# A change to a kernel

A Trainium2 kernel in raw Bass. Each change is traced through the code before it is run; then its result is given, and at the end why.

## The inputs

The reference program's inputs, by name, type and shape:

~~~text
x: float32 [64, 128, 512]
ctx_2048: float32 [64, 128, 512]
mask_BxS2_bk0: bool [64, 128]
L0_ffn_G: float32 [512, 8]
L0_ffn_gate_w: float32 [8, 64, 512]
L0_ffn_up_w: float32 [8, 64, 512]
L0_ffn_down_w: float32 [8, 512, 64]
L0_ffn_lora_A: float32 [8, 16, 512]
L0_ffn_lora_B: float32 [8, 512, 16]
~~~

## The kernel

This version passes the check below. Parts that the changes do not touch are left out, as marked.

~~~python
from contextlib import ExitStack
import numpy as np
import concourse.bass as bass
from concourse import mybir
F32 = mybir.dt.float32
F32R = mybir.dt.float32r
BF16 = mybir.dt.bfloat16
I32 = mybir.dt.int32
U32 = mybir.dt.uint32
U8 = mybir.dt.uint8
ALU = mybir.AluOpType
ACT = mybir.ActivationFunctionType
AX = mybir.AxisListType
B, S, D = 64, 128, 512
P = 128
KD = D // P
E, FE, R = 8, 64, 16
TOK = B * S
EPS = 1e-5
BIG = 1e30
SCALE = 1.0 / np.sqrt(float(D))
TB = 4
NB = B // TB
# ... lines 24 to 29 left out
XW, SHIFT, RSTD, W1, ROW1, W2, ROW2, TOKEN = 520, 512, 513, 514, 515, 516, 517, 518
ZW = D + XW
# ... lines 32 to 55 left out
RX, RC, RE = 11, 6, 16
assert RC % 2 == 0
CG, CT = D, D + E
CW = CT + KD * (S + E)
RO, RS = 9, 12
RI = RO + RS
IDENT, BEFORE, BASE, ROW0, LAST0, IOTA, NEXT, PART, SIGN, LOW, IDS, STRIPS, PACK = np.cumsum(
    [0, P, P, 2 * E, 2 * E, 2 * E, E, SEG, 1, 1, 1, TB, 2 * E]).tolist()
NCONST = PACK + len(GROUPS)
def xattn_moe(nc, x, cc, mask, wg, dn, g, consts, out):
    with ExitStack() as stack:
        def sb_of(held, name, shape, dt=F32):
            return held.enter_context(nc.sbuf_tensor(name, [P] + shape, dt))
        def sb(name, shape, dt=F32):
# ... lines 70 to 74 left out
        bank0, bank1, bank2, bank3 = (bank(f"bank{i}") for i in range(4))
        rd_ps = [stack.enter_context(nc.psum_tensor(f"rd{i}", [P, 1024], F32)) for i in range(2)]
        RD, RG = 256, 768
        xT_ps, sc_ps, pT_ps, rt_ps = bank0, bank1, bank2, bank3
# ... lines 79 to 85 left out
        g_strip, g_parts = sb("g_strip", [KD, GP]), sb("g_parts", [S])
        const_sb = sb("const_sb", [NCONST])
        ident = const_sb[:, IDENT:IDENT + P]
        before, after, ones, tile_of = sb("before", [P], BF16), sb("after", [P], BF16), sb("ones", [P], BF16), sb("tile_of", [B], BF16)
        base = sb("base", [2 * E], BF16)
        nhalf = sb("nhalf", [2, TB])
        pad, zeros = sb("pad", [ZW]), sb("zeros", [S])
# ... lines 93 to 99 left out
        counts, filled, n_blocks = sb("counts", [2, E], I32), sb("filled", [2, E], I32), sb("n_blocks", [2, E], I32)
        left_i, total127, filled128 = sb("left_i", [2, E], I32), sb("total127", [2, E]), sb("filled128", [2, E])
# ... lines 102 to 105 left out
        lanes, skip = sb("lanes", [2, COVER - KA], BF16), sb("skip", [2, COVER - KA], I32)
        expert, table, first_row = sb("expert", [2]), sb("table", [4]), sb("first_row", [2, NQ], I32)
        packed = sb("packed", [2, len(GROUPS)], I32)
        with ExitStack() as sweep:
            dn_hi = sb_of(sweep, "dn_hi", [2, D])
            x_sb = sb_of(sweep, "x_sb", [RX, D + E])
            cc_sb = sb_of(sweep, "cc_sb", [RC, CW])
            mask_sb, any_sb = sb_of(sweep, "mask_sb", [S], U8), sb_of(sweep, "any_sb", [1])
            bias, valid = sb_of(sweep, "bias", [S + E], BF16), sb_of(sweep, "valid", [B])
# ... lines 115 to 118 left out
            std1 = sb_of(sweep, "std1", [2, TB])
            xn, xnT = sb_of(sweep, "xn", [2, D]), sb_of(sweep, "xnT", [2, KD, P])
            masked, rowmin = sb_of(sweep, "masked", [2, S]), sb_of(sweep, "rowmin", [2, 1])
            prob, rowsum, rinv = sb_of(sweep, "prob", [2, S]), sb_of(sweep, "rowsum", [2, 1]), sb_of(sweep, "rinv", [2, 1])
            pT = sb_of(sweep, "pT", [2, S])
            xe = sb_of(sweep, "xe", [RE, XW])
# ... lines 125 to 135 left out
        x_loaded = [sem(f"x_loaded{i}") for i in range(RX)]
# ... lines 137 to 143 left out
        xT_done, xnT_ready, scores_done = map(sem, ("xT_done", "xnT_ready", "scores_done"))
# ... lines 145 to 148 left out
        strips_done, strips_ready, prod_done, prod_ready, part_ready = map(
            sem, ("strips_done", "strips_ready", "prod_done", "prod_ready", "part_ready"))
# ... lines 151 to 153 left out
        lsum_ready, linv_ready, count_done, place_ready, row_ready, token_ready, weight_ready = map(
            sem, ("lsum_ready", "linv_ready", "count_done", "place_ready", "row_ready", "token_ready", "weight_ready"))
        x1_scattered = [sem(f"x1_scattered{i}") for i in range(RE // TB)]
# ... lines 157 to 166 left out
        def dn_part(i):
            return (dn_a, dn_b)[i % 2][:, i // 2, 0:D]
# ... lines 169 to 177 left out
        def in_sweep(t, stage):
            return 0 <= t - stage < B
# ... lines 180 to 187 left out
        def _(sp):
            def load_x(n):
                if n >= RX:
                    sp.wait_ge(x1_ready, n - RX + 1)
                sp.dma_start(x_sb[:, n % RX, 0:D], x[n]).then_inc(x_loaded[n % RX], 16)
# ... lines 193 to 213 left out
            for n in range(5, B):
# ... lines 215 to 221 left out
                if n % 6 == 4 and (n - 10) // 6 in range(E):
# ... lines 223 to 225 left out
                    sp.dma_start(x1_rows[at:at + P, :], pad[:, D:ZW]).then_inc(padded[0], 16)
# ... lines 227 to 229 left out
            def load_block(q):
                k, at = divmod(q, NQ)
# ... lines 232 to 234 left out
                if k == 0:
                    sp.dma_start(rows_of(q)[:, D:ZW], x1_rows[bass.ds(first, P), :]).then_inc(row_loaded[q % RI], 16)
                else:
                    sp.dma_start(rows_of(q), z_rows[bass.ds(first, P), :]).then_inc(row_loaded[q % RI], 16)
            def scattered(batches):
                for i in range(RE // TB):
                    sp.wait_ge(x1_scattered[i], all_left(batches, i, RE // TB) * TB)
# ... lines 242 to 247 left out
            for q in range(2 * NQ):
# ... lines 249 to 253 left out
                if q == KA:
                    sp.wait_ge(tabT_ready, 2)
                    scattered(NB)
# ... lines 257 to 264 left out
        def _(pe):
# ... lines 266 to 272 left out
            def by_feature(n, k, width):
                at = CT + k * (S + E)
                return cc_sb[:, n % RC, at:at + width]
            def scores(n):
                pe.wait_ge(xnT_ready, n + 1)
                pe.wait_ge(cc_loaded[n % RC], 16 * (n // RC + 1))
                if n >= 1:
                    pe.wait_ge(masked_ready, n)
                    pe.wait_ge(part_ready, n)
# ... lines 282 to 284 left out
                pe.matmul(sc_ps[:, 0:S + E], tile_of[:, n:n + 1].broadcast_to([P, S]), bias[:], start=True, stop=False)
                for k in range(KD):
                    if k == KD // 2 and n >= 1:
                        turn_prob(n - 1)
                    mm = pe.matmul(sc_ps[:, 0:S + E], xnT[:, n % 2, k, :], by_feature(n, k, S + E), start=False, stop=(k == KD - 1))
                mm.then_inc(scores_done, 1)
            def strips_by_g(i):
# ... lines 292 to 297 left out
                for k in range(0, KD, 2):
                    for j in range(4):
                        mm = pe.matmul(rd_ps[0][j * GP:(j + 1) * GP, STRIP:STRIP + S], g_strip[:, k + j % 2, :], by_feature(2 * i + j // 2, k + j % 2, S),
                                       start=(k == 0), stop=(k == KD - 2))
                mm.then_inc(strips_done, 1)
            def context_by_g(i):
                pe.wait_ge(strips_ready, i + 1)
                pe.matmul(rd_ps[0][:, PROD:PROD + 2 * E], g_parts[:], const_sb[:, STRIPS:STRIPS + 2 * E], start=True, stop=True).then_inc(prod_done, 1)
# ... lines 306 to 311 left out
            def turn_prob(n):
# ... lines 313 to 315 left out
                pe.transpose(pT_ps[:, 0:S], prob[:, n % 2, :], ident).then_inc(pT_done, 1)
# ... lines 317 to 350 left out
            def turn_table(i):
                (lo, hi), (first, last) = blocks_of(i), groups_of(i)
                pe.wait_ge(table_ready, 2 * i + 2)
                for k in range(4):
                    what = const_sb[:, PACK + first:PACK + last] if k < 2 else ident[:, lo:hi]
# ... lines 356 to 367 left out
            for t in range(SWEEP):
                if in_sweep(t, 1):
# ... lines 370 to 374 left out
                if in_sweep(t, 2) and t % 2 == 0:
                    context_by_g((t - 2) // 2)
                if in_sweep(t, 0):
                    turn_x(t)
                if in_sweep(t, 2):
                    readout(t - 2)
                if in_sweep(t, 1) and t % 2 == 1:
                    strips_by_g((t - 1) // 2)
                if in_sweep(t, 7) and (t - 7) % TB == 0:
# ... lines 384 to 400 left out
            def expert_at(q):
                k, at = divmod(q, NQ)
# ... lines 403 to 422 left out
            def down(q, at):
# ... lines 424 to 428 left out
                pe.matmul(y_ps[j][:], ggT_a[:, j, :], a_flat[:, bass.ds(at, D)], start=True, stop=False)
                pe.matmul(y_ps[j][:], ggT_b[:, j, :], b_flat[:, bass.ds(at, D)], start=False, stop=True).then_inc(y_done, 1)
# ... lines 431 to 433 left out
            for t in range(TICKS):
                turn, into, gated, back = (in_tick(t, i) for i in range(4))
                if t == 1:
                    pe.wait_ge(part_ready, B)
# ... lines 438 to 451 left out
                if t == RANKED:
                    rank(NB - 1)
                if t == SHARED:
                    total(NB)
# ... lines 456 to 462 left out
        def _(act):
            def keep_xT(n):
                act.wait_ge(xT_done, n + 1)
                if n >= 2:
                    act.wait_ge(scores_done, n - 1)
                act.copy(xnT[:, n % 2, :, :], xT_ps[:].rearrange("p (k s) -> p k s", k=KD)).then_inc(xnT_ready, 1)
            def keep_pT(n):
# ... lines 470 to 472 left out
                act.activation(pT[:, n % 2, :], pT_ps[:, 0:S], ACT.Copy, scale=valid[:, n:n + 1]).then_inc(pT_ready, 1)
            def keep_strips(i):
# ... lines 475 to 477 left out
                act.copy(g_parts[:], rd_ps[0][:, STRIP:STRIP + S]).then_inc(strips_ready, 1)
            def keep_prod(i):
                slot = 2 * i % RC
                act.wait_ge(prod_done, i + 1)
                act.copy(cc_sb[:, slot:slot + 2, CG:CT], rd_ps[0][:, PROD:PROD + 2 * E].rearrange("p (n e) -> p n e", n=2)).then_inc(prod_ready, 1)
            def normalise_x(n):
                m, b = divmod(n, TB)
                if m < 2:
                    act.wait_ge(early_step, 5 * early_group(n) + 5)
                else:
                    act.wait_ge(x_norm_ready, 2 * (m - 1))
                if n >= 2:
                    act.wait_ge(xT_done, n - 1)
                act.activation(xn[:, n % 2, :], x_sb[:, n % RX, 0:D], ACT.Identity, scale=norm[:, m % 2, 0, b, 1:2],
                               bias=norm[:, m % 2, 0, b, 0:1]).then_inc(xn_ready, 1)
            def down_hi(i):
                act.wait_ge(dn_loaded, 16 * (i + 1))
                if i >= 2:
                    act.wait_ge(dn_ready, i - 1)
                act.activation(dn_hi[:, i % 2, :].bitcast(F32R), dn_part(i).bitcast(F32), ACT.Copy, scale=const_sb[:, SIGN:SIGN + 1]).then_inc(dn_hi_ready, 1)
            def down_left(i):
                act.wait_ge(dn_hi_ready, i + 1)
                act.activation(dn_part(i).bitcast(F32), dn_part(i).bitcast(F32), ACT.Copy, scale=const_sb[:, LOW:LOW + 1]).then_inc(dn_low_left, 1)
            def softmax_exp(n):
                act.wait_ge(masked_ready, n + 1)
                if n >= 2:
                    act.wait_ge(pT_done, n - 1)
# ... lines 505 to 510 stand in the diff
                act.activation(lexp[:], lexp[:], ACT.Exp).then_inc(lexp_ready, 1)
            act.dma_start(mask_sb[0:B, :], mask).then_inc(mask_loaded, 16)
            act.dma_start(const_sb[:], consts).then_inc(const_loaded, 16)
            act.dma_start(g_sb[:], g).then_inc(g_loaded, 16)
            act.wait_ge(const_loaded, 16)
            act.copy(tile_of[:], ident[:, 0:B]).then_inc(before_ready, 1)
            act.copy(before[:], const_sb[:, BEFORE:BEFORE + P]).then_inc(before_ready, 1)
            act.copy(base[:], const_sb[:, BASE:BASE + 2 * E]).then_inc(before_ready, 1)
            normalise_x(0)
            act.wait_ge(valid_done, 1)
            act.copy(valid[:], rt_ps[:, 0:B]).then_inc(valid_ready, 1)
            act.wait_ge(valid_ready, 1)
            for t in range(SWEEP):
                if in_sweep(t, 2) and t % 2 == 0:
# ... lines 525 to 530 stand in the diff
                    down_hi(SUMS_AT.index(t + 2))
                if t in SUMS_AT:
                    down_left(SUMS_AT.index(t))
                if in_sweep(t, 0):
                    keep_xT(t)
                if in_sweep(t, 1):
                    softmax_exp(t - 1)
                if in_sweep(t, -1):
                    normalise_x(t + 1)
                if in_sweep(t, 8) and (t - 8) % TB == 0:
                    router_exp((t - 8) // TB)
            def normalise(q):
                row = rows_of(q)
                act.wait_ge(row_loaded[q % RI], 16 * (q // RI + 1))
                act.activation(row[:, 0:D], row[:, D:2 * D], ACT.Identity, scale=row[:, D + RSTD:D + RSTD + 1],
                               bias=row[:, D + SHIFT:D + SHIFT + 1]).then_inc(h_ready, 1)
            def keep_hT(q):
                act.wait_ge(hT_done, q + 1)
                if q >= 2:
                    act.wait_ge(gu_done, q - 1)
                act.copy(hT[:, q % 2, :, :], hT_ps[q % 2][:].rearrange("p (k s) -> p k s", k=KD)).then_inc(hT_ready, 1)
            def half_tanh(q):
                act.wait_ge(gu_done, q + 1)
                if q >= 2:
                    act.wait_ge(t1_ready, q - 1)
                act.activation(th[:, q % 2, :], gu_ps[q % 2][:, 0:FE], ACT.Tanh, scale=0.5).then_inc(th_ready, 1)
            def gated_hi(q):
                act.wait_ge(ggT_done, q + 1)
                if q >= 2:
                    act.wait_ge(y_done, q - 1)
                act.copy(ggT_a[0:KG, q % 2, :], gT_ps[0:KG, 0:P]).then_inc(hi_ready, 1)
            normalise(0)
            normalise(1)
            for t in range(TICKS):
# ... lines 565 to 573 left out
                if t == SHARED - 1:
                    router_exp(NB - 1)
        @block.vector
        def _(dve):
            def early_stats(n):
                dve.wait_ge(x_loaded[n % RX], 16 * (n // RX + 1))
                if n >= 2:
                    dve.wait_ge(mv1_ready, n - 1)
                dve.bn_stats(st1[:, n % 2, :], x_sb[:, n % RX, 0:D]).then_inc(st1_done, 1)
# ... lines 583 to 585 left out
            def stats_x(n):
                m, b = divmod(n, TB)
                dve.wait_ge(x_loaded[n % RX], 16 * (n // RX + 1))
                if m >= 4 and b == 0:
                    dve.wait_ge(moment, MOMENTS * (m - 3))
                dve.bn_stats(stats[:, (m - 1) % 2, 0, b, :], x_sb[:, n % RX, 0:D]).then_inc(x_stats, 1)
            def kinds(j):
                return slice(0 if j + 1 < NB else 1, 2)
            def moment_sums(j):
                of = stats[:, j % 2, kinds(j), :, :]
                if j + 1 < NB:
# ... lines 597 to 600 left out
                else:
                    dve.wait_ge(norm_step, 3 * (j - 1))
                    dve.wait_ge(x_norm_ready, 2 * min(j - 1, NB - 2))
                dve.tensor_tensor(apart[:, kinds(j), :], of[:, :, :, 1], of[:, :, :, 4], ALU.subtract).then_inc(moment, 1)
                dve.tensor_tensor(means[:, kinds(j), :], of[:, :, :, 1], of[:, :, :, 4], ALU.add).then_inc(moment, 1)
                dve.tensor_tensor(sums[:, kinds(j), :], of[:, :, :, 2], of[:, :, :, 5], ALU.add).then_inc(moment, 1)
            def moment_square(j):
                dve.wait_ge(moment, MOMENTS * (j - 1) + 1)
                dve.scalar_tensor_tensor(out=apart[:, kinds(j), :], in0=apart[:, kinds(j), :], scalar=D / 4.0, in1=apart[:, kinds(j), :],
                                         op0=ALU.mult, op1=ALU.mult).then_inc(moment, 1)
            def moment_add(j):
                dve.wait_ge(moment, MOMENTS * (j - 1) + 4)
                dve.tensor_tensor(sums[:, kinds(j), :], sums[:, kinds(j), :], apart[:, kinds(j), :], ALU.add).then_inc(moment, 1)
            def moment_var(j):
                dve.wait_ge(moment, MOMENTS * (j - 1) + 5)
                dve.tensor_scalar(var[:, kinds(j), :], sums[:, kinds(j), :], 1.0 / D, EPS, ALU.mult, ALU.add).then_inc(moment, 1)
            def x_norm(m):
                dve.wait_ge(x_scale_ready, m - 1)
                dve.wait_ge(moment, MOMENTS * (m - 1))
                dve.wait_ge(part_ready, TB * (m - 1))
                dve.scalar_tensor_tensor(out=norm[:, m % 2, 0, :, 0], in0=means[:, 0, :], scalar=-0.5, in1=norm[:, m % 2, 0, :, 1],
                                         op0=ALU.mult, op1=ALU.mult).then_inc(x_norm_ready, 1)
                dve.tensor_tensor(std1[:, m % 2, :], var[:, 0, :], norm[:, m % 2, 0, :, 1], ALU.mult).then_inc(x_norm_ready, 1)
            def mask_rows():
                dve.wait_ge(mask_loaded, 16)
                dve.tensor_reduce(any_sb[0:B, :], mask_sb[0:B, :], AX.X, ALU.max).then_inc(any_ready, 1)
                dve.memset(bias[:], 0.0).then_inc(bias_ready, 1)
                dve.wait_ge(any_ready, 1)
                dve.wait_ge(bias_ready, 1)
# ... lines 630 to 642 stand in the diff
                    dve.wait_ge(x1_ready, n - 1)
                dve.reciprocal(rinv[:, n % 2, :], rowsum[:, n % 2, :]).then_inc(rinv_ready, 1)
            def add_readout(n):
                m, b = divmod(n, TB)
                dve.wait_ge(rinv_ready, n + 1)
                dve.wait_ge(readout_done, n + 1)
                if n >= RE and b == 0:
                    slots = RE // TB
                    dve.wait_ge(x1_scattered[m % slots], 16 * TB * (m // slots))
                dve.wait_ge(part_ready, n + 1)
                dve.scalar_tensor_tensor(out=xe[:, n % RE, 0:D + E], in0=rd_ps[n % 2][:, RD:RG + E], scalar=rinv[:, n % 2, :], in1=x_sb[:, n % RX, :],
                                         op0=ALU.mult, op1=ALU.add).then_inc(x1_ready, 1)
            def stats_x1(n):
                m, b = divmod(n, TB)
                dve.wait_ge(x1_ready, n + 1)
                if m >= 2 and b == 0:
                    dve.wait_ge(moment, MOMENTS * (m - 1))
                dve.bn_stats(stats[:, (m + 1) % 2, 1, b, :], xe[:, n % RE, 0:D]).then_inc(x1_stats, 1)
            def slots_of(m):
                at = TB * m % RE
                return slice(at, at + TB)
            def best(n):
                m, b = divmod(n, TB)
                dve.wait_ge(x1_ready, n + 1)
                if m >= 2 and b == 0:
                    dve.wait_ge(gap_step, 2 * (m - 1))
                dve.max(top[:, m % 2, b, :], xe[:, n % RE, D:D + E]).then_inc(top_ready, 1)
            def which_best(n):
                m, b = divmod(n, TB)
# ... lines 672 to 674 left out
                dve.max_index(which[:, m % 2, b, :], top[:, m % 2, b, :], xe[:, n % RE, D:D + E]).then_inc(which_ready, 1)
# ... lines 676 to 684 left out
            def choose_hot(m):
# ... lines 686 to 688 left out
                dve.tensor_tensor(hot[:, m % 2, :, :].rearrange("p b (k e) -> p b k e", k=2),
                                  pair[:].rearrange("p b (k o) -> p b k o", o=1).broadcast_to([P, TB, 2, E]),
                                  const_sb[:, IOTA:IOTA + E].rearrange("p (b k e) -> p b k e", b=1, k=1).broadcast_to([P, TB, 2, E]),
                                  ALU.is_equal).then_inc(hot_ready, 1)
            def locate_place(m):
                counted = rt_ps[:, 0:TB * 2 * E]
                dve.wait_ge(count_done, m + 1)
                dve.wait_ge(hot_ready, m + 1)
                if m >= 1:
                    dve.wait_ge(row_ready, m)
                dve.tensor_tensor(place[:].rearrange("p b k e -> p (b k e)"), counted, hot[:, m % 2, :, :].rearrange("p b f -> p (b f)"),
                                  ALU.mult).then_inc(place_ready, 1)
            def locate_row(m):
                dve.wait_ge(place_ready, m + 1)
                with nc.allow_low_precision(reason="one row number and zeros, exact in float32"):
                    dve.tensor_reduce(xe[:, slots_of(m), ROW1:ROW2 + 1:2].bitcast(I32), place[:], AX.X, ALU.add).then_inc(row_ready, 1)
            def weigh_sum(m):
                dve.wait_ge(lexp_ready, m + 1)
                dve.tensor_reduce(lsum[:], lexp[:, :, 0:E], AX.X, ALU.add).then_inc(lsum_ready, 1)
            def weigh_inverse(m):
                dve.wait_ge(lsum_ready, m + 1)
                dve.reciprocal(linv[:], lsum[:]).then_inc(linv_ready, 1)
            def weigh_row(m):
                own = slots_of(m)
                dve.wait_ge(linv_ready, m + 1)
# ... lines 714 to 721 stand in the diff
                dve.wait_ge(mean_ready, 1)
                dve.tensor_tensor(g_strip[:, :, 0:E], g_sb[:], g_mean[:].rearrange("p (k e) -> p k e", k=1).broadcast_to([P, KD, E]), ALU.subtract).then_inc(g_centred, 1)
            EARLY = 4
            q_here = const_sb[:, PART:PART + 1]
            def per_pass(at, n):
                return const_sb[:, at:at + 2 * n].rearrange("p (k e) -> p k e", k=2)
            def tally():
                return rt_ps[:, 0:2 * E].rearrange("p (k e) -> p k e", k=2)
            def early_counts():
                dve.wait_ge(tab_set, 5)
                dve.wait_ge(total_done, 1)
                dve.tensor_tensor(counts[:], tally(), per_pass(ROW0, E), ALU.subtract).then_inc(tab_step, 1)
            def early_filled():
                dve.wait_ge(tab_step, 1)
                dve.tensor_scalar(filled[:], counts[:], 7, None, ALU.logical_shift_right).then_inc(tab_step, 1)
            def early_scan():
                dve.wait_ge(tab_step, 2)
                dve.tensor_scalar(scan[0][:, :, Z:Z + E], filled[:], 1.0, None, ALU.mult).then_inc(tab_step, 1)
                dve.tensor_scalar(filled128[:], filled[:], -float(P), None, ALU.mult).then_inc(tab_step, 1)
            def late_counts():
                dve.wait_ge(total_done, 2)
                dve.tensor_tensor(total127[:], tally(), per_pass(LAST0, E), ALU.subtract).then_inc(tab_step, 1)
            def late_left():
                dve.wait_ge(tab_step, 17)
                dve.tensor_tensor(left_i[:], total127[:], filled128[:], ALU.add).then_inc(tab_step, 1)
# ... lines 747 to 749 left out
            def late_count():
                dve.wait_ge(tab_step, 19)
                dve.tensor_scalar(n_left[:], n_blocks[:], 1.0, None, ALU.mult).then_inc(tab_step, 1)
            def late_sums():
                dve.wait_ge(tab_step, 39)
                dve.tensor_reduce(expert[:], picked[:], AX.X, ALU.add).then_inc(tab_step, 1)
                dve.tensor_reduce(jumps[:], jump[:], AX.X, ALU.add).then_inc(tab_step, 1)
            def overlap_sums():
                dve.wait_ge(over_step, 4)
                dve.tensor_reduce(over[:], jump[:], AX.X, ALU.add).then_inc(over_step, 1)
            def sum_step(done, i, n):
                have, to, step = scan[i % 2], scan[1 - i % 2], 1 << i
                dve.wait_ge(tab_step, done + i)
                dve.tensor_tensor(to[:, :, Z:Z + n], have[:, :, Z:Z + n], have[:, :, Z - step:Z - step + n], ALU.add).then_inc(tab_step, 1)
            def place_blocks(done, n):
                dve.wait_ge(tab_step, done)
                dve.tensor_scalar(past[:, :, 0:n], scan[1][:, :, Z:Z + n], q_here, None, ALU.is_le).then_inc(tab_step, 1)
                dve.tensor_scalar(row_at[:, :, 0:n + 1], scan[1][:, :, Z - 1:Z + n], q_here, -float(P), ALU.subtract, ALU.mult).then_inc(tab_step, 1)
            def place_starts(done, n):
                dve.wait_ge(tab_step, done + 2)
                dve.tensor_tensor(row_at[:, :, 0:n + 1], row_at[:, :, 0:n + 1], starts[:, :, 0:n + 1], ALU.add).then_inc(tab_step, 1)
            def jump_blocks(done, n):
                dve.wait_ge(tab_step, done)
                dve.tensor_tensor(jump[:, :, 0:n], row_at[:, :, 1:n + 1], row_at[:, :, 0:n], ALU.subtract).then_inc(tab_step, 1)
                dve.tensor_tensor(picked[:, :, 0:n], past[:, :, 0:n],
                                  const_sb[:, NEXT:NEXT + n].rearrange("p (k e) -> p k e", k=1).broadcast_to([P, 2, n]), ALU.mult).then_inc(tab_step, 1)
            def jump_past(done, n):
                dve.wait_ge(tab_step, done + 2)
                dve.tensor_tensor(jump[:, :, 0:n], jump[:, :, 0:n], past[:, :, 0:n], ALU.mult).then_inc(tab_step, 1)
                dve.tensor_reduce(expert[:], picked[:, :, 0:n], AX.X, ALU.add).then_inc(tab_step, 1)
            def jump_sums(done, n):
                dve.wait_ge(tab_step, done + 4)
                dve.tensor_reduce(jumps[:], jump[:, :, 0:n], AX.X, ALU.add).then_inc(tab_step, 1)
            def set_table(done):
                dve.wait_ge(tab_step, done)
                dve.tensor_tensor(jumps[:], jumps[:], row_at[:, :, 0], ALU.add).then_inc(tab_step, 1)
                dve.tensor_scalar(table[:, 0:2], expert[:], 1.0, None, ALU.mult).then_inc(table_ready, 1)
            def set_rows(done):
                dve.wait_ge(tab_step, done + 1)
                dve.tensor_scalar(table[:, 2:4], jumps[:], float(NOWHERE), None, ALU.min).then_inc(table_ready, 1)
            def keep_skip():
                dve.wait_ge(lanes_done, 1)
                dve.tensor_scalar(skip[:].rearrange("p k q -> p (k q)"), rt_ps[:, OVER:OVER + 2 * (COVER - KA)], q_here, float(ROWS),
                                  ALU.is_gt, ALU.mult).then_inc(skip_ready, 1)
            def keep_table(i):
                (lo, hi), (first, last) = blocks_of(i), groups_of(i)
                at = TABLES[i] + 2 * (last - first)
                dve.wait_ge(tabT_done, i + 1)
                dve.tensor_copy(packed[KEPT:KEPT + 1, :, first:last], rt_ps[KEPT:KEPT + 1, TABLES[i]:at].rearrange("p (k g) -> p k g", k=2))
                dve.tensor_copy(first_row[KEPT:KEPT + 1, :, lo:hi],
                                rt_ps[KEPT:KEPT + 1, at:at + 2 * (hi - lo)].rearrange("p (k q) -> p k q", k=2)).then_inc(tabT_ready, 1)
            dve.memset(zeros[:], 0.0)
            dve.memset(g_strip[:, :, E:GP], 0.0).then_inc(g_centred, 1)
            dve.memset(scan[0][:], 0.0).then_inc(tab_set, 1)
            dve.memset(scan[1][:], 0.0).then_inc(tab_set, 1)
            dve.memset(starts[:], float(NOWHERE)).then_inc(tab_set, 1)
            dve.memset(bounds[:], 0.0).then_inc(tab_set, 1)
            early_stats(0)
            early_mean(0)
            early_stats(1)
            early_mean(1)
            mask_rows()
            for n in (2, 3):
                early_stats(n)
                early_mean(n)
# ... lines 815 to 821 stand in the diff
                if in_sweep(t, 3):
                    which_best(t - 3)
                if j is not None:
                    moment_sums(j)
                if in_sweep(t, 2):
                    row_weights(t - 2)
                if j is not None:
                    moment_square(j)
                if in_sweep(t, 6) and (t - 6) % TB == 0:
                    choose_pair((t - 6) // TB)
                if j is not None:
                    moment_add(j)
                if in_sweep(t, 8) and (t - 8) % TB == 0:
# ... lines 835 to 841 stand in the diff
                    early_counts()
                if t == TALLY + 2:
                    sum_step(EARLY, 0, E)
                if t == TALLY + 3:
                    place_blocks(EARLY + 3, E)
                if t == TALLY + 4:
                    jump_past(EARLY + 6, E)
                if t == TALLY + 5:
                    set_rows(EARLY + 11)
                if in_sweep(t, 6) and (t - 6) % TB == 0:
                    choose_hot((t - 6) // TB)
                if j is not None:
                    moment_var(j)
                if in_sweep(t, 8) and (t - 8) % TB == 0:
                    locate_row((t - 8) // TB)
                if in_sweep(t, 9) and (t - 9) % TB == 0:
                    weigh_row((t - 9) // TB)
                if t == 1:
                    centre_g()
                if t >= 3:
                    for n in read_ahead(t):
                        stats_x(n)
                else:
                    for n in read_ahead(t)[0:1]:
                        early_stats(n)
# ... lines 867 to 874 left out
                if in_sweep(t, 2):
# ... lines 876 to 894 left out
                if in_sweep(t, 2):
                    best(t - 2)
                if t % TB == 2 and t // TB + 1 in range(2, NB):
                    x_norm(t // TB + 1)
                if in_sweep(t, 8) and (t - 8) % TB == 0:
# ... lines 900 to 904 left out
            choose_pair(NB - 1)
            moment_sums(NB)
            choose_hot(NB - 1)
            moment_square(NB)
            moment_add(NB)
            moment_var(NB)
# ... lines 911 to 914 left out
            def gated(q):
# ... lines 916 to 919 left out
                dve.scalar_tensor_tensor(out=halves(t1[:, j, :])[:, 0:3:2, :], in0=halves(th[:, j, :]), scalar=1.0, in1=halves(gu_ps[j][:, 0:FE]),
                                         op0=ALU.add, op1=ALU.mult).then_inc(t1_ready, 1)
# ... lines 922 to 924 left out
                dve.tensor_tensor(gg[:, j, :].rearrange("p (i c) -> p i c", i=2), t1[:, j, :].rearrange("p (i c) -> p i c", i=2),
                                  twice(gu_ps[j][:, FE:GU]), ALU.mult).then_inc(gg_ready, 1)
# ... lines 927 to 932 left out
                dve.tensor_copy(ggT_a[KG:P, q % 2, :], ggT_a[0:Q, q % 2, :].bitcast(F32))
                dve.tensor_copy(ggT_b[KG:P, q % 2, :], ggT_a[2 * Q:KG, q % 2, :].bitcast(F32)).then_inc(again, 1)
            def add_expert(q):
                (k, at), row = divmod(q, NQ), rows_of(q)
                weight, to = D + (W1, W2)[k], D + (ROW2, TOKEN)[k]
                dve.wait_ge(y_done, q + 1)
                if KA <= at < COVER:
                    dve.wait_ge(skip_ready, 1)
                    place_at = row[:, to:to + 1].bitcast(I32)
                    dve.tensor_tensor(place_at, place_at, skip[:, k, at - KA:at - KA + 1], ALU.add)
                dve.scalar_tensor_tensor(out=row[:, D:2 * D], in0=y_ps[q % 2][:], scalar=row[:, weight:weight + 1], in1=row[:, D:2 * D],
                                         op0=ALU.mult, op1=ALU.add).then_inc(z_ready, 1)
            dve.memset(t1[:, :, Q:2 * Q], 2.0)
            for t in range(TICKS):
                into, part, back = (in_tick(t, i) for i in (1, 2, 3))
                if into is not None:
                    gated(into)
                if part is not None:
                    gated_lo(part)
                    gated_again(part)
                if back is not None:
                    add_expert(back)
                if t == RANKED + 1:
                    locate_place(NB - 1)
# ... lines 957 to 963 stand in the diff
                    late_counts()
                if t == COUNTED + 1:
                    late_left()
                if t == COUNTED + 2:
                    late_blocks()
                if t == COUNTED + 3:
                    late_count()
                if t == SUMMED:
                    late_sums()
                if t == TABLE:
                    keep_table(1)
                if t == OVERLAP:
                    overlap_sums()
                if t == SKIP:
                    keep_skip()
        @block.gpsimd
        def _(pool):
            def early_norms(i):
                lo, hi = early[i]
                m, b, done = lo // TB, slice(lo % TB, lo % TB + hi - lo), 5 * i
                pool.wait_ge(mv1_ready, hi)
                if i >= 1:
                    pool.wait_ge(early_step, done)
                pool.tensor_scalar(var[:, 0, b], mv[:, m, b, 1], EPS, None, ALU.add).then_inc(early_step, 1)
                pool.tensor_scalar(neg[:, 0, b], mv[:, m, b, 0], -1.0, None, ALU.mult).then_inc(early_step, 1)
                pool.wait_ge(early_step, done + 2)
                pool.tensor_tensor(norm[:, m, 0, b, 1], var[:, 0, b], nhalf[:, 0, b], ALU.pow).then_inc(early_step, 1)
                pool.wait_ge(early_step, done + 3)
                pool.tensor_tensor(norm[:, m, 0, b, 0], neg[:, 0, b], norm[:, m, 0, b, 1], ALU.mult).then_inc(early_step, 1)
                pool.tensor_tensor(std1[:, m, b], var[:, 0, b], norm[:, m, 0, b, 1], ALU.mult).then_inc(early_step, 1)
            def x_scale(m):
                pool.wait_ge(moment, MOMENTS * (m - 1))
                pool.wait_ge(xn_ready, TB * (m - 1))
                pool.tensor_tensor(norm[:, m % 2, 0, :, 1], var[:, 0, :], nhalf[:, 0, :], ALU.pow).then_inc(x_scale_ready, 1)
            def norms(m):
                own = slice(TB * m % RE, TB * m % RE + TB)
                pool.wait_ge(moment, MOMENTS * (m + 1))
                pool.wait_ge(which_ready, TB * m + TB)
                if m >= 1:
                    pool.wait_ge(norm_step, 3 * m)
                pool.tensor_scalar(neg[:, 1, :], means[:, 1, :], -0.5, None, ALU.mult).then_inc(norm_step, 1)
# ... lines 1005 to 1010 stand in the diff
                pool.wait_ge(norm_step, 3 * m + 3)
                if m >= 1:
                    pool.wait_ge(weight_ready, m)
                pool.tensor_tensor(lexp[:, :, 0:E], mine, mine[:, :, 0:1].broadcast_to([P, TB, E]), ALU.subtract).then_inc(gap_step, 1)
                pool.wait_ge(gap_step, 2 * m + 1)
                pool.tensor_tensor(lexp[:, :, 0:E], lexp[:, :, 0:E], xe[:, own, RSTD:RSTD + 1].broadcast_to([P, TB, E]), ALU.mult).then_inc(gap_step, 1)
            def rows_at(row, at):
                return bass.IndirectOffsetOnAxis(ap=row[:, at:at + 1].bitcast(I32), axis=0)
            def turn_gaps(m):
                pool.wait_ge(gap_step, 2 * m + 2)
                pool.wait_ge(pair_ready, m + 1)
                pool.tensor_tensor(lexp[:, :, E], lexp[:, :, 1], turned[:], ALU.mult).then_inc(turn_step, 1)
                pool.wait_ge(turn_step, 2 * m + 1)
                pool.tensor_tensor(lexp[:, :, E + 1], lexp[:, :, 1], lexp[:, :, E], ALU.subtract).then_inc(turn_step, 1)
            def scatter_x1(n):
                m, row = n // TB, xe[:, n % RE, :]
                pool.wait_ge(row_ready, m + 1)
                pool.wait_ge(norm_step, 3 * m + 3)
                pool.wait_ge(token_ready, m + 1)
                pool.wait_ge(weight_ready, m + 1)
                pool.indirect_dma_start(out=x1_rows[:, :], out_offset=rows_at(row, ROW1), in_=row, in_offset=None,
                                        bounds_check=ROWS - 1, oob_is_err=False).then_inc(x1_scattered[m % (RE // TB)], 16)
            def down_parts(i):
                pool.wait_ge(dn_low_left, i + 1)
                pool.tensor_tensor(dn_part(i), dn_part(i).bitcast(F32), dn_hi[:, i % 2, :], ALU.add).then_inc(dn_ready, 1)
            def scatter_block(q):
                row = rows_of(q)
                pool.wait_ge(z_ready, q + 1)
                if q < NQ:
                    pool.indirect_dma_start(out=z_rows[:, :], out_offset=rows_at(row, D + ROW2), in_=row, in_offset=None,
                                            bounds_check=ROWS - 1, oob_is_err=False).then_inc(row_left[q % RI], 16)
                else:
                    pool.indirect_dma_start(out=out[:, :], out_offset=rows_at(row, D + TOKEN), in_=row[:, D:2 * D], in_offset=None,
                                            bounds_check=TOK - 1, oob_is_err=False).then_inc(row_left[q % RI], 16)
            one, two, others = (slice(Z + i * E, Z + (i + 1) * E) for i in range(3))
            q_here, last_rows, first_rows = const_sb[:, PART:PART + 1], *(
                const_sb[:, at:at + 2 * E].rearrange("p (k e) -> p k e", k=2) for at in (LAST0, ROW0))
            def late_one():
                pool.wait_ge(tab_step, 20)
                pool.tensor_scalar(scan[0][:, :, one], filled128[:], -1.0 / P, None, ALU.mult).then_inc(tab_step, 1)
            def late_two():
                pool.wait_ge(tab_step, 21)
                pool.tensor_scalar(scan[0][:, :, two], n_left[:], 2.0, None, ALU.min).then_inc(tab_step, 1)
                pool.tensor_scalar(starts[:, :, 2 * E:SEG], n_left[:], -float(P), None, ALU.mult).then_inc(tab_step, 1)
            def late_others():
                pool.wait_ge(tab_step, 23)
                pool.tensor_tensor(scan[0][:, :, others], n_left[:], scan[0][:, :, two], ALU.subtract).then_inc(tab_step, 1)
                pool.tensor_tensor(starts[:, :, E:2 * E], starts[:, :, 2 * E:SEG], total127[:], ALU.add).then_inc(tab_step, 1)
            def late_starts():
                pool.wait_ge(tab_step, 25)
                pool.tensor_tensor(starts[:, :, E:2 * E], starts[:, :, E:2 * E], last_rows, ALU.add).then_inc(tab_step, 1)
                pool.tensor_scalar(starts[:, :, 2 * E:SEG], scan[0][:, :, two], float(P), None, ALU.mult).then_inc(tab_step, 1)
            def late_thirds():
                pool.wait_ge(tab_step, 27)
                pool.tensor_tensor(starts[:, :, 2 * E:SEG], starts[:, :, 2 * E:SEG], starts[:, :, E:2 * E], ALU.add).then_inc(tab_step, 1)
            def late_scan(i):
                have, to, step = scan[i % 2], scan[1 - i % 2], 1 << i
                pool.wait_ge(tab_step, 28 + i)
                pool.tensor_tensor(to[:, :, Z:Z + SEG], have[:, :, Z:Z + SEG], have[:, :, Z - step:Z - step + SEG], ALU.add).then_inc(tab_step, 1)
            def late_past():
                pool.wait_ge(tab_step, 33)
                pool.tensor_scalar(past[:], scan[1][:, :, Z:Z + SEG], q_here, None, ALU.is_le).then_inc(tab_step, 1)
                pool.tensor_scalar(row_at[:], scan[1][:, :, Z - 1:Z + SEG], q_here, -float(P), ALU.subtract, ALU.mult).then_inc(tab_step, 1)
            def late_rows():
                pool.wait_ge(tab_step, 35)
                pool.tensor_tensor(row_at[:], row_at[:], starts[:], ALU.add).then_inc(tab_step, 1)
                pool.tensor_tensor(picked[:], past[:], const_sb[:, NEXT:NEXT + SEG].rearrange("p (k e) -> p k e", k=1).broadcast_to([P, 2, SEG]),
                                   ALU.mult).then_inc(tab_step, 1)
            def late_jump():
# ... lines 1080 to 1082 left out
                pool.tensor_tensor(jump[:], jump[:], past[:], ALU.mult).then_inc(tab_step, 1)
            def late_table():
                pool.wait_ge(tab_step, 41)
                pool.tensor_tensor(jumps[:], jumps[:], row_at[:, :, 0], ALU.add).then_inc(tab_step, 1)
                pool.tensor_scalar(table[:, 0:2], expert[:], 1.0, None, ALU.mult).then_inc(table_ready, 1)
                pool.wait_ge(tab_step, 42)
                pool.tensor_scalar(table[:, 2:4], jumps[:], float(NOWHERE), None, ALU.min).then_inc(table_ready, 1)
# ... lines 1090 to 1092 left out
            def overlap_jump():
                pool.wait_ge(over_step, 2)
                pool.tensor_tensor(jump[:], bounds[:, :, 1:], bounds[:, :, 0:SEG], ALU.subtract).then_inc(over_step, 1)
                pool.wait_ge(over_step, 3)
                pool.tensor_tensor(jump[:], jump[:], past[:], ALU.mult).then_inc(over_step, 1)
            def overlap_rows():
                pool.wait_ge(over_step, 5)
                pool.wait_ge(table_ready, 4)
                pool.tensor_tensor(over[:], over[:], table[:, 2:4], ALU.subtract).then_inc(over_step, 1)
                pool.wait_ge(over_step, 6)
                pool.tensor_scalar(over[:], over[:], 0.0, float(P), ALU.max, ALU.min).then_inc(over_step, 1)
            def overlap_lanes():
                pool.wait_ge(over_step, 7)
                for k in range(2):
                    pool.tensor_scalar(lanes[:, k, :], ident[:, KA:COVER], over[:, k:k + 1], None, ALU.mult).then_inc(over_step, 1)
            pool.memset(ones[:], 1.0).then_inc(ones_set, 1)
            pool.memset(nhalf[:], -0.5).then_inc(set_up, 1)
            pool.memset(avg, 1.0 / D).then_inc(avg_set, 1)
            pool.memset(pad[:], 0.0).then_inc(pad_set, 1)
            pool.wait_ge(set_up, 1)
            for i in range(len(early)):
                early_norms(i)
            pool.wait_ge(pad_set, 1)
            pool.wait_ge(const_loaded, 16)
            pool.tensor_scalar(after[:], const_sb[:, BEFORE:BEFORE + P], -1.0, 1.0, ALU.mult, ALU.add).then_inc(after_set, 1)
            pool.tensor_scalar(pad[:, D + ROW2:D + TOKEN + 1].bitcast(I32), const_sb[:, PART:PART + 1].broadcast_to([P, 2]), float(ROWS), None, ALU.add).then_inc(pad_set, 1)
            for t in range(SWEEP):
# ... lines 1120 to 1125 stand in the diff
                    norms((t - 6) // TB)
                if in_sweep(t, 7) and (t - 7) % TB == 0:
                    gaps((t - 7) // TB)
                    turn_gaps((t - 7) // TB)
                if t in SUMS_AT:
                    down_parts(SUMS_AT.index(t))
# ... lines 1132 to 1137 stand in the diff
                scatter_block(q)
                if q % 3 == 2 and q // 3 in range(TB):
                    scatter_x1(B - TB + q // 3)
                if q == COUNTED + 1:
                    late_one()
                    late_two()
                if q == COUNTED + 2:
                    late_others()
                if q == COUNTED + 3:
                    late_starts()
                if q == COUNTED + 4:
                    late_thirds()
                    late_scan(0)
                if q == COUNTED + 5:
                    late_scan(1)
                    late_scan(2)
                if q == COUNTED + 6:
                    late_scan(3)
                    late_scan(4)
                if q == COUNTED + 7:
                    late_past()
                if q == COUNTED + 8:
                    late_rows()
                if q == COUNTED + 9:
# ... lines 1162 to 1172 left out
def kernel(x, ctx_2048, mask_BxS2_bk0, L0_ffn_G, L0_ffn_gate_w, L0_ffn_up_w, L0_ffn_down_w, L0_ffn_lora_A, L0_ffn_lora_B):
# ... lines 1174 to 1178 left out
    by_feature = ctx.transpose(0, 2, 1).reshape(B, KD, P, S).transpose(0, 2, 1, 3)
    by_feature = np.concatenate([by_feature, np.broadcast_to(g, (B, P, KD, E))], 3).reshape(B, P, KD * (S + E))
# ... lines 1181 to 1201 left out
    consts[:, IDS:IDS + TB] = np.arange(P)[:, None] + P * np.arange(TB)
# ... lines 1203 to 1209 left out
    args.append(nc.dram_tensor("out_x", (TOK, D), F32, kind="ExternalOutput").ap())
    xattn_moe(nc, *args)
    return run_bass_kernel_spmd(nc, [arrays], core_ids=[0]).results[0]["out_x"].reshape(B, S, D)
~~~

## The check

Each version is built for the chip and then run in the instruction-level simulator with its race detector on. The run must end, and the outputs must be finite and agree with the reference within bounds. A version can fail by a data race, a semaphore race, a deadlock, NaN or inf, wrong values, a read of memory that it has not written, or a refusal by the build. The simulator fills memory that was never written with NaN and refuses most reads of bytes that still belong to an earlier tile.

## Change 1, to the kernel above

~~~diff
--- before.py
+++ after.py
@@ -505,6 +505,10 @@
                     act.wait_ge(rinv_ready, n - 1)
                 act.activation(prob[:, n % 2, :], masked[:, n % 2, :], ACT.Exp, scale=-1.0, bias=rowmin[:, n % 2, :],
                                accum_out=rowsum[:, n % 2, :]).then_inc(prob_ready, 1)
+            def keep_part(n):
+                m, b = divmod(n, TB)
+                act.wait_ge(scores_done, n + 1)
+                act.activation(x_sb[:, n % RX, D:D + E], sc_ps[:, S:S + E], ACT.Copy, scale=std1[:, m % 2, b:b + 1]).then_inc(part_ready, 1)
             def router_exp(m):
                 act.wait_ge(gap_step, 2 * m + 2)
                 act.wait_ge(turn_step, 2 * m + 2)
@@ -525,6 +529,8 @@
                     keep_strips((t - 2) // 2)
                 if in_sweep(t, 2):
                     keep_pT(t - 2)
+                if in_sweep(t, 1):
+                    keep_part(t - 1)
                 if in_sweep(t, 2) and t % 2 == 0:
                     keep_prod((t - 2) // 2)
                 if t + 2 in SUMS_AT:
@@ -630,13 +636,11 @@
                 dve.tensor_scalar(bias[0:B, 0:S], mask_sb[0:B, :], any_sb[0:B, :], BIG, ALU.subtract, ALU.mult).then_inc(bias_ready, 1)
             def mask_scores(n):
                 dve.wait_ge(scores_done, n + 1)
+                dve.wait_ge(part_ready, n + 1)
                 if n >= 2:
                     dve.wait_ge(prob_ready, n - 1)
                 dve.tensor_tensor_reduce(masked[:, n % 2, :], sc_ps[:, 0:S], zeros[:], -SCALE, 3e38, ALU.add, ALU.min,
                                          rowmin[:, n % 2, :]).then_inc(masked_ready, 1)
-            def keep_part(n):
-                m, b = divmod(n, TB)
-                dve.tensor_scalar(x_sb[:, n % RX, D:D + E], sc_ps[:, S:S + E], std1[:, m % 2, b:b + 1], None, ALU.mult).then_inc(part_ready, 1)
             def row_weights(n):
                 dve.wait_ge(prob_ready, n + 1)
                 if n >= 2:
@@ -714,8 +718,6 @@
                 dve.scalar_tensor_tensor(out=xe[:, own, W1:W2 + 1:2], in0=lexp[:, :, E:E + 2], scalar=0.5,
                                          in1=linv[:].rearrange("p (b o) -> p b o", o=1).broadcast_to([P, TB, 2]),
                                          op0=ALU.mult, op1=ALU.mult).then_inc(weight_ready, 1)
-            def number(m):
-                dve.tensor_scalar(xe[:, slots_of(m), TOKEN].bitcast(I32), const_sb[:, IDS:IDS + TB], float(TB * P * m), None, ALU.add).then_inc(token_ready, 1)
             def centre_g():
                 dve.wait_ge(mean_done, 1)
                 dve.tensor_copy(g_mean[:], pT_ps[:, GMEAN:GMEAN + E]).then_inc(mean_ready, 1)
@@ -815,7 +817,6 @@
             for t in range(SWEEP):
                 if in_sweep(t, 1):
                     mask_scores(t - 1)
-                    keep_part(t - 1)
                 j = t // TB if t % TB == 2 and t // TB in range(1, NB) else None
                 if j is not None:
                     stats_x1(t - 3)
@@ -835,7 +836,6 @@
                     locate_place((t - 8) // TB)
                 if in_sweep(t, 9) and (t - 9) % TB == 0:
                     weigh_inverse((t - 9) // TB)
-                    number((t - 9) // TB)
                 if in_sweep(t, 3) and j is None:
                     stats_x1(t - 3)
                 if t == TALLY + 1:
@@ -957,7 +957,6 @@
                     locate_row(NB - 1)
                 if t == SHARED:
                     weigh_sum(NB - 1)
-                    number(NB - 1)
                     weigh_inverse(NB - 1)
                     weigh_row(NB - 1)
                 if t == COUNTED:
@@ -1005,6 +1004,9 @@
                 pool.tensor_tensor(xe[:, own, RSTD], var[:, 1, :], nhalf[:, 1, :], ALU.pow).then_inc(norm_step, 1)
                 pool.wait_ge(norm_step, 3 * m + 2)
                 pool.tensor_tensor(xe[:, own, SHIFT], neg[:, 1, :], xe[:, own, RSTD], ALU.mult).then_inc(norm_step, 1)
+            def number(m):
+                own = slice(TB * m % RE, TB * m % RE + TB)
+                pool.tensor_scalar(xe[:, own, TOKEN].bitcast(I32), const_sb[:, IDS:IDS + TB], float(TB * P * m), None, ALU.add).then_inc(token_ready, 1)
             def gaps(m):
                 mine = top[:, m % 2, :, :]
                 own = slice(TB * m % RE, TB * m % RE + TB)
@@ -1120,6 +1122,8 @@
                 if in_sweep(t, 10):
                     pool.wait_ge(x1_ready, min(t - 2, B))
                     scatter_x1(t - 10)
+                if in_sweep(t, 9) and (t - 9) % TB == 0:
+                    number((t - 9) // TB)
                 if t % TB == 2 and t // TB + 1 in range(2, NB):
                     x_scale(t // TB + 1)
                 if in_sweep(t, 6) and (t - 6) % TB == 0:
@@ -1132,6 +1136,7 @@
             for n in range(SWEEP - 10, B - TB):
                 scatter_x1(n)
             norms(NB - 1)
+            number(NB - 1)
             gaps(NB - 1)
             turn_gaps(NB - 1)
             for q in range(2 * NQ):
~~~

### Trace

1. Hunks in order.
 - ACT gains `keep_part(n)`: it waits on scores_done, reads sc_ps[:, S:S+E] (bank1) and std1, writes x_sb[:, n % RX, D:D+E], and increments part_ready.
 - The ACT loop calls `keep_part(t - 1)` after `keep_pT(t - 2)`.
 - DVE `mask_scores` gains `part_ready, n + 1`; the DVE `keep_part` goes, with its call.
 - DVE `number` and its two calls go.
 - Pool gains `number(m)`: it reads const_sb IDS, writes xe TOKEN, increments token_ready, and is called at (t-9)%TB==0 and after `norms(NB - 1)`.

2. Operand legality. ACT reads fp32 PSUM and writes SBUF with Copy and a [P,1] scale, the form `keep_pT` uses. Pool `number` touches only SBUF; its int32 output from a float add matches the form of the pad setup. IDS + 512·m is below 8192, exact in fp32.

3. Bank1 sharing. Can ACT and DVE read it together? The Trainium skill's PSUM page makes even two reads of one bank and quadrant an error. `mask_scores(n)` waits for part_ready n+1, so DVE reads after ACT. `scores(n+1)` waits for masked_ready n+1 and part_ready n+1 before PE writes, and `keep_part(n+1)` waits for scores_done n+2. All three engines are serialized.

4. Who writes std1 before ACT reads it? For m<2 the fifth early_step of a group is std1, and `normalise_x(n)` waits for `5 * early_group(n) + 5` on ACT itself, a tick or more earlier. For m=2, `normalise_x(8)` waits for x_norm_ready 2, which includes the std1 write; m=15 waits for 28, likewise. Overwrite: `x_norm(m)` waits for part_ready TB*(m-1). At m=2 that is 4, so parts 0..3, the users of std1[:, 0], are finished. Closed both ways.

5. x_sb columns 512..519. Reader: `add_readout(n)` already waits for part_ready n+1. Reuse: keep_part(11) overwrites slot 0, read by add_readout(0). Formerly both ran on DVE; does anything order ACT? `load_x(11)` waits for x1_ready 1, its DMA raises x_loaded, `stats_x(11)` waits for that, the moments and `x_norm(2)` follow, and ACT waits for x_norm_ready 2 before normalise_x(8). The chain uses semaphores throughout and repeats for later n.

6. Cycle through part_ready? DVE tick t starts with mask_scores(t-1), now behind ACT keep_part(t-1), hence behind the tail of ACT tick t-1: normalise_x(t) and perhaps router_exp.
 - t=1: ACT has done keep_xT(0) and normalise_x(1); PE runs scores(0); closes.
 - t=4: normalise_x(4) needs early statistics, which DVE issues by tick 2, since from t=3 only stats_x runs.
 - t=8: normalise_x(8) needs x_norm(2), DVE tick 6.
 - t=9: router_exp(0) sits at ACT tick 8 and needs Pool gaps at tick 7. That needs moment and pair_ready from DVE tick 6, and weight_ready only for m≥1, from DVE tick 4m+5. All precede DVE tick 4m+9.

7. At ACT's head, keep_pT(t-2) needs turn_prob(t-2), which sits inside scores(t-1); that needs prob_ready from ACT tick t-1. keep_part then needs the end of the same scores(t-1), and keep_prod comes after. No loop. Some waits of keep_strips and keep_pT are left out; the printed lines show no backward one.

8. Pool `number` and the slot. D+E is 520, so add_readout writes TOKEN (518) as a logit column, and best and max_index read it. Could number(m) at tick 4m+9 clobber a logit? `norms(m)` on Pool at tick 4m+6 waited for which_ready 4m+4, so all four rows are indexed, after their add_readout. For m=4 the scatter of group 0 must have read its rows: add_readout(16) waits for x1_scattered, and it precedes which_ready. The next occupant waits for the scatter, which waits for token_ready. Closed. Columns 514..517, which DVE writes, do not overlap 518.

9. Counts. `norms(NB - 1)` after the loop and weigh_row(14) at t=65 inside it fix SWEEP at 66. number(0) runs at t=9 and scatter_x1(0) at t=10; number(14) runs at t=65, then scatters 56..59. number(15) follows norms(15), before scatters 60..63 in the q loop. token_ready reaches 16 from one engine; no self-wait comes before its increment. const_loaded was waited for on Pool. part_ready likewise has only ACT as incrementer and ends at B, which PE's `t == 1` wait needs.

10. Forecast: no fault found. The riskiest access is the ACT write to the reused x_sb columns, closed by `sp.wait_ge(x1_ready, n - RX + 1)` and the chain to x_norm_ready. The version should pass.

Verdict before the run: it passes the check (chance of passing: 88 in 100).

### Result

The version passed the check. It also gave the right result on a Trainium2 chip.

## Why change 1 passed

A near version failed with a data race:

~~~text
PsumBankConflict: PSUM bank conflict (core 0): Activation READ(bank1) and the earlier DVE READ(bank1) both use PSUM bank 1, partitions 0-31, and nothing orders them: the earlier instruction is DVE instruction #18 and engine Activation is only synchronized with DVE instructions through #13.
[cut]
~~~

From that version to this one:

~~~diff
--- before.py
+++ after.py
@@ -530,4 +530,6 @@
                 if in_sweep(t, 2):
                     keep_pT(t - 2)
+                if in_sweep(t, 1):
+                    keep_part(t - 1)
                 if in_sweep(t, 2) and t % 2 == 0:
                     keep_prod((t - 2) // 2)
@@ -536,6 +538,4 @@
                 if t in SUMS_AT:
                     down_left(SUMS_AT.index(t))
-                if in_sweep(t, 1):
-                    keep_part(t - 1)
                 if in_sweep(t, 0):
                     keep_xT(t)
@@ -637,4 +637,5 @@
             def mask_scores(n):
                 dve.wait_ge(scores_done, n + 1)
+                dve.wait_ge(part_ready, n + 1)
                 if n >= 2:
                     dve.wait_ge(prob_ready, n - 1)
~~~

The change gives `sc_ps` (bank1) a second reader. `keep_part`, now on ACT, reads `sc_ps[:, S:S+E]`, while DVE's `mask_scores` reads `sc_ps[:, 0:S]`. Both wait for `scores_done, n + 1`, and that wait alone does not order one against the other. The columns are disjoint, but the rule works by bank: the Trainium skill's PSUM page counts two engines in one bank and quadrant at once as a collision, reads against reads included.

The line that keeps it right is `dve.wait_ge(part_ready, n + 1)` in `mask_scores`. DVE reads only after ACT's read has completed. PE's `scores(n+1)` then waits for `masked_ready` and `part_ready`, so the next ACT read follows the previous DVE read as well.

The near version lacks that wait, and its message reports exactly this: an Activation READ and a DVE READ of bank1 that nothing orders. The message does not print the source lines; the pair is likely `keep_part` and `mask_scores`, the printed readers of `sc_ps`. In the kernel before the change both reads were DVE instructions, so there was no second reading engine to collide with.

The diff's added wait supplies the missing order.

The trace in hindsight. Step 3 decided it: it asked whether ACT and DVE could read bank1 together and closed the question with the `part_ready` n+1 wait, the line whose absence left the near version's reads unordered. Step 10 ranked the reused `x_sb` columns as riskiest, while the near version broke at bank1. Steps 6 and 7, which looked for a cycle through the new wait, are borne out by a run that ended. Step 7 rested partly on left-out waits of `keep_strips` and `keep_pT`, and said so. The recounts hold: SWEEP is 66, `number(14)` runs at t=65, and the loop after it scatters 56..59. The chip's right result is a separate observation from the simulator's pass.

To carry over. When one of two reads of a PSUM bank moves to another engine, check that a semaphore orders the two reads even if their columns are disjoint, and that the bank's next writer waits for both.
